# A change to a kernel

A Trainium2 kernel in Tile for eight cores. Each change is traced through the code before it is run; then its result is given, and at the end why.

## The inputs

From the reference program:

~~~python
kernel_name = 'mk_conv_attn_hybrid_d2_conv_nchw384_r4_2e5aeb'
~~~

The reference program's inputs, by name, type and shape, before any split over the cores:

~~~text
x: bfloat16 [32, 96, 32, 32]
L0_conv_qkv_w: bfloat16 [96, 288]
L0_conv_proj_w: bfloat16 [96, 96]
L0_conv_proj_b: bfloat16 [96]
L0_conv_ln_g: bfloat16 [96]
L0_conv_ln_b: bfloat16 [96]
L0_conv_fc1_w: bfloat16 [96, 384]
L0_conv_fc1_b: bfloat16 [384]
L0_conv_fc2_w: bfloat16 [384, 96]
L0_conv_fc2_b: bfloat16 [96]
L1_attn_Wk: bfloat16 [96, 96]
L1_attn_Wq: bfloat16 [96, 96]
L1_attn_Wv: bfloat16 [96, 96]
L1_attn_Wp: bfloat16 [96, 96]
L1_attn_bp: bfloat16 [96]
L1_ffn_W1: bfloat16 [384, 96]
L1_ffn_b1: bfloat16 [384]
L1_ffn_W2: bfloat16 [96, 384]
L1_ffn_b2: bfloat16 [96]
~~~

## The kernel

This version passes the check below.

~~~python
import math
import concourse.bass as bass
from concourse import mybir
from concourse.masks import make_identity
AF = mybir.ActivationFunctionType
ALU = mybir.AluOpType
AX = mybir.AxisListType
BF = mybir.dt.bfloat16
F32 = mybir.dt.float32
ET = mybir.EngineType
C = 96
L = 1024
NW = 4
G8 = [list(range(8))]
EXPSET = "natural_log_exp_and_others"
def input_shard_spec():
    return {}
def blocks(nc, t, bs, val, dtype_fill=0.0):
    n = t.shape[1] // bs
    nc.gpsimd.memset(t, val)
    v = t.rearrange("p (n b) -> p n b", b=bs)
    nc.gpsimd.affine_select(out=v, in_=v, pattern=[[-bs, n], [0, bs]], compare_op=ALU.is_ge, fill=0.0, base=0, channel_multiplier=1)
    nc.gpsimd.affine_select(out=v, in_=v, pattern=[[bs, n], [0, bs]], compare_op=ALU.is_ge, fill=0.0, base=bs - 1, channel_multiplier=-1)
def bins():
    return [
        [(0, 0, 512)],
        [(0, 512, 512)],
        [(1, 128, 512)],
        [(2, 256, 512)],
        [(1, 640, 384), (3, 384, 128)],
        [(2, 768, 256), (6, 768, 256)],
        [(3, 512, 512)],
        [(4, 512, 512)],
        [(5, 640, 384), (7, 896, 128)],
    ]
def kernel(tc, ins, outs):
    nc = tc.nc
    out = outs[0]
    pid = nc.sync.partition_id()
    with (
        tc.sbuf_pool(name="cst", bufs=1) as cst,
        tc.sbuf_pool(name="wk", bufs=2) as wk,
        tc.sbuf_pool(name="w1", bufs=1) as w1,
        tc.sbuf_pool(name="sm", bufs=3) as sm,
        tc.sbuf_pool(name="pt", bufs=6) as ptp,
        tc.psum_pool(name="mp", bufs=3) as mp,
        tc.psum_pool(name="sp", bufs=2) as sp,
        tc.psum_pool(name="op", bufs=1) as opp,
        tc.manual_schedule(engines={ET.Activation, ET.PE, ET.DVE, ET.Pool}),
    ):
        K = Kern(tc, nc, ins, out, pid, cst, wk, w1, sm, ptp, mp, sp, opp)
        K.build()
class Kern:
    def __init__(self, tc, nc, ins, out, pid, cst, wk, w1, sm, ptp, mp, sp, opp):
        self.__dict__.update(locals())
        self.S = {}
    def mtile(self, shape, dt=F32):
        t = self.mp.tile([128, 512] if dt == F32 else [128, 1024], dt, name="mps", tag="m")
        return t
    def consts0(self):
        nc, cst, ins = self.nc, self.cst, self.ins
        self.x = []
        xv = ins["x"].rearrange("b c h w -> b c (h w)")
        for w in range(NW):
            t = cst.tile([C, L], BF, name=f"x{w}")
            self.x.append(t)
        nc.sync.dma_start(self.x[0][:], xv[bass.ds(self.pid, 1)].rearrange("b c f -> (b c) f"))
        def load(name, shape, src, eng=nc.sync):
            t = cst.tile(shape, BF, name=name)
            eng.dma_start(t[:], src)
            return t
        self.qkvw = load("qkvw", [C, 288], ins["L0_conv_qkv_w"][:, :])
        self.fc1w = load("fc1w", [C, 384], ins["L0_conv_fc1_w"][:, :], nc.gpsimd)
        self.fc2w = load("fc2w", [128, 3, C], ins["L0_conv_fc2_w"].rearrange("(k p) c -> p k c", p=128), nc.gpsimd)
        self.projw = load("projw", [C, C], ins["L0_conv_proj_w"][:, :], nc.gpsimd)
        vecs = cst.tile([C, 8], BF, name="vecs")
        for i, n in enumerate(["L0_conv_ln_g", "L0_conv_ln_b", "L0_conv_fc2_b", "L0_conv_proj_b", "L1_attn_bp", "L1_ffn_b2"]):
            nc.gpsimd.dma_start(vecs[:, i : i + 1], ins[n].rearrange("(c o) -> c o", o=1))
        self.fc1b = load("fc1b", [128, 3], ins["L0_conv_fc1_b"].rearrange("(k p) -> p k", p=128), nc.gpsimd)
        self.vecs = vecs
        for w in range(1, NW):
            nc.sync.dma_start(self.x[w][:], xv[bass.ds(self.pid + 8 * w, 1)].rearrange("b c f -> (b c) f"))
        wqkv = cst.tile([C, 3, C], BF, name="wqkv")
        for i, n in enumerate(["L1_attn_Wq", "L1_attn_Wk", "L1_attn_Wv"]):
            nc.sync.dma_start(wqkv[:, i, :], ins[n][:, :])
        self.wqkv = wqkv
        self.wp = load("wp", [C, C], ins["L1_attn_Wp"][:, :])
        self.w1r = load("w1r", [76, 5, C], ins["L1_ffn_W1"][0:380, :].rearrange("(g r) c -> r g c", g=5))
        self.w2r = load("w2r", [C, 384], ins["L1_ffn_W2"][:, :])
        self.w1c = cst.tile([97, 384], BF, name="w1c")
        nc.vector.memset(self.w1c[:], 0.0)
        nc.sync.dma_start(self.w1c[96:97, :], ins["L1_ffn_b1"].rearrange("(o n) -> o n", o=1))
        self.ident = cst.tile([128, 128], BF, name="ident")
        make_identity(nc, self.ident[:])
        self.gnm = cst.tile([C, C], F32, name="gnm")
        blocks(nc, self.gnm[:], 3, 1.0 / 3)
        self.hm = cst.tile([C, C], F32, name="hm")
        blocks(nc, self.hm[:], 12, 2.0 / math.pi)
        self.onec = cst.tile([128, 1], BF, name="onec")
        nc.vector.memset(self.onec[:], 1.0)
        self.cen = cst.tile([C, C], F32, name="cen")
        nc.gpsimd.memset(self.cen[:], -1.0 / C)
        nc.gpsimd.affine_select(out=self.cen[:], in_=self.cen[:], pattern=[[-1, C]], compare_op=ALU.not_equal, fill=1.0 - 1.0 / C, base=0, channel_multiplier=1)
    def consts1(self):
        nc, cst = self.nc, self.cst
        V = nc.vector
        vf = cst.tile([C, 8], F32, name="vf")
        V.tensor_copy(vf[:, 0:6], self.vecs[:, 0:6])
        self.vf = vf
        fc1g = cst.tile([C, 384], F32, name="fc1g")
        V.tensor_scalar(fc1g[:], self.fc1w[:], vf[:, 0:1], None, ALU.mult)
        p = self.mtile(None)
        nc.tensor.matmul(p[:C, 0:384], self.cen[:], fc1g[:], start=True, stop=True)
        self.fc1c = cst.tile([C, 384], BF, name="fc1c")
        V.tensor_copy(self.fc1c[:], p[:C, 0:384])
        p = self.mtile(None)
        for k in range(3):
            nc.tensor.matmul(p[:, k : k + 1], self.fc1w[:, 128 * k : 128 * k + 128], self.vecs[:, 1:2], start=True, stop=True, skip_group_check=True)
        nc.tensor.matmul(p[:C, 4:5], self.projw[:], self.vecs[:, 2:3], start=True, stop=True, skip_group_check=True)
        self.fb = cst.tile([128, 4], F32, name="fb")
        V.tensor_tensor(self.fb[:, 0:3], p[:, 0:3], self.fc1b[:], ALU.add)
        self.b0 = cst.tile([C, 1], F32, name="b0")
        V.tensor_tensor(self.b0[:], p[:C, 4:5], vf[:, 3:4], ALU.add)
        p = self.mtile(None, BF)
        nc.tensor.transpose(p[:C, 0:C], self.qkvw[:, 0:C], self.ident[:C, :C])
        self.wqT = cst.tile([C, C], BF, name="wqT")
        V.tensor_copy(self.wqT[:], p[:C, 0:C])
        p = self.mtile(None, BF)
        for k in range(3):
            nc.tensor.transpose(p[:C, 128 * k : 128 * k + 128], self.fc2w[:, k, :], self.ident[:])
        f2T = cst.tile([C, 384], BF, name="f2T")
        V.tensor_copy(f2T[:], p[:C, 0:384])
        p = self.mtile(None)
        for k in range(3):
            nc.tensor.matmul(p[:, C * k : C * k + C], f2T[:, 128 * k : 128 * k + 128], self.projw[:], start=True, stop=True, skip_group_check=True)
        self.w2p = cst.tile([128, 3, C], BF, name="w2p")
        V.tensor_copy(self.w2p[:].rearrange("p a b -> p (a b)"), p[:, 0:288])
    def consts2(self):
        nc, cst = self.nc, self.cst
        V = nc.vector
        wf = cst.tile([C, 288], F32, name="wf")
        V.tensor_copy(wf[:], self.wqkv[:].rearrange("p a b -> p (a b)"))
        p = self.mtile(None)
        nc.tensor.matmul(p[:C, 0:288], self.cen[:], wf[:], start=True, stop=True)
        self.wpad = cst.tile([C, 2, 2, 6, 32], BF, name="wpad")
        nc.gpsimd.memset(self.wpad[:].rearrange("p a b c d -> p (a b c d)"), 0.0)
        for a in range(2):
            for r in range(2):
                V.tensor_copy(self.wpad[:, a, r, :, 16 * r : 16 * r + 16], p[:C, 96 * a : 96 * a + 96].rearrange("p (j d) -> p j d", d=16))
        self.wv = cst.tile([C, C], BF, name="wv")
        V.tensor_copy(self.wv[:], p[:C, 192:288])
        pm = cst.tile([C, C], F32, name="pm")
        blocks(nc, pm[:], 16, 1.0)
        self.hsel = cst.tile([C, 6], F32, name="hsel")
        V.tensor_reduce(self.hsel[:], pm[:].rearrange("p (h d) -> p h d", d=16), AX.X, ALU.max)
        self.vp = []
        for i in range(2):
            t = cst.tile([128, 48, 17], BF, name=f"vp{i}")
            nc.gpsimd.memset(t[:].rearrange("p a b -> p (a b)"), 1.0)
            self.vp.append(t)
    def consts3(self):
        nc, cst = self.nc, self.cst
        V = nc.vector
        self.identf = cst.tile([128, 128], F32, name="identf")
        V.tensor_copy(self.identf[:], self.ident[:])
        rs = cst.tile([76, 5], F32, name="rs")
        V.tensor_reduce(rs[:], self.w1r[:], AX.X, ALU.add)
        o76 = cst.tile([76, 76], F32, name="o76")
        nc.gpsimd.memset(o76[:], -1.0 / (76 * 96))
        p = self.mtile(None)
        nc.tensor.matmul(p[:76, 0:5], o76[:], rs[:], start=True, stop=True)
        nm = cst.tile([76, 5], F32, name="nm")
        V.tensor_copy(nm[:], p[:76, 0:5])
        s1 = cst.tile([76, 5, C], BF, name="s1")
        for g in range(5):
            nc.scalar.activation(s1[:, g, :], self.w1r[:, g, :], AF.Sign, bias=nm[:, g : g + 1])
        cm = cst.tile([76, 5], F32, name="cm")
        V.tensor_reduce(cm[:], s1[:], AX.X, ALU.add)
        V.tensor_scalar(cm[:], cm[:], 1.0 / C, None, ALU.mult)
        s1c = cst.tile([76, 5, C], BF, name="s1c")
        V.tensor_tensor(s1c[:], s1[:], cm[:].unsqueeze(2).broadcast_to([76, 5, C]), ALU.subtract)
        p = self.mtile(None, BF)
        for g in range(5):
            nc.tensor.transpose(p[:C, 76 * g : 76 * g + 76], s1c[:, g, :], self.ident[:76, :76])
        V.tensor_copy(self.w1c[0:C, 0:380], p[:C, 0:380])
        yield
        rs2 = cst.tile([C, 1], F32, name="rs2")
        V.tensor_reduce(rs2[:], self.w2r[:], AX.X, ALU.add)
        b19 = cst.tile([C, C], F32, name="b19")
        nc.gpsimd.memset(b19[:, 95:96], 0.0)
        blocks(nc, b19[:, 0:95], 19, -1.0 / (19 * 384))
        p = self.mtile(None)
        nc.tensor.matmul(p[:C, 0:1], b19[:], rs2[:], start=True, stop=True)
        nm2 = cst.tile([C, 1], F32, name="nm2")
        V.tensor_copy(nm2[:], p[:C, 0:1])
        s2 = cst.tile([C, 384], BF, name="s2")
        nc.scalar.activation(s2[:], self.w2r[:], AF.Sign, bias=nm2[:])
        self.w2t = cst.tile([128, 3, C], BF, name="w2t")
        p = self.mtile(None, BF)
        for k in range(3):
            nc.tensor.transpose(p[:, C * k : C * k + C], s2[:, 128 * k : 128 * k + 128], self.ident[:C, :C])
        V.tensor_copy(self.w2t[:].rearrange("p a b -> p (a b)"), p[:, 0:288])
        nc.vector.memset(self.w2t[:, :, 95:96], 0.0)
        yield
        self.ones_f = cst.tile([1, 128], F32, name="ones_f")
        V.memset(self.ones_f[:], 1.0)
        self.tn2 = []
        for w in range(NW):
            t = cst.tile([97, L], BF, name=f"tn2_{w}")
            nc.gpsimd.memset(t[96:97, :], 1.0)
            self.tn2.append(t)
        gm = cst.tile([32, 32], F32, name="gm")
        nc.gpsimd.memset(gm[:, 30:32], 0.0)
        blocks(nc, gm[:, 0:30], 6, 1.0)
        gd = nc.dram_tensor("gmask_d", [32, 32], F32)
        nc.sync.dma_start(gd[:, :], gm[:])
        self.gmask = cst.tile([128, 4, 32], F32, name="gmask")
        gv = gd[:, :].rearrange("(w c) n -> c w n", c=8)
        nc.sync.dma_start(self.gmask[:], gv[bass.ds(self.pid, 1)].broadcast_to([128, 4, 32]))
        self.valid = cst.tile([128, 4], F32, name="valid")
        V.tensor_reduce(self.valid[:], self.gmask[:], AX.X, ALU.max)
        self.G = []
        for i in range(2):
            t = cst.tile([1, 32], F32, name=f"G{i}")
            V.memset(t[:], 0.0)
            self.G.append(t)
        yield
    def lnstats(self, src, eps, dst, mode):
        nc, sm, wk = self.nc, self.sm, self.wk
        V = nc.vector
        sq = wk.tile([C, L], BF, name="lnsq", tag="lnsq")
        eng = V if mode == 0 else nc.gpsimd
        for n in range(2):
            sl = slice(512 * n, 512 * n + 512)
            eng.tensor_tensor(sq[:, sl], src[:, sl], src[:, sl], ALU.mult)
        yield
        if mode:
            yield
        p = self.mtile(None)
        for i in range(8):
            nc.tensor.matmul(p[:, i : i + 1], src[:, 128 * i : 128 * i + 128], self.onec[:C, :], start=True, stop=True, skip_group_check=True)
        for i in range(8):
            nc.tensor.matmul(p[:, 8 + i : 9 + i], sq[:, 128 * i : 128 * i + 128], self.onec[:C, :], start=True, stop=True, skip_group_check=True)
        m = sm.tile([128, 16], F32, name="lnm", tag="lnm")
        V.tensor_scalar(m[:], p[:, 0:16], 1.0 / C, None, ALU.mult)
        var = sm.tile([128, 8], F32, name="lnv", tag="lnv")
        V.tensor_tensor(var[:], m[:, 0:8], m[:, 0:8], ALU.mult)
        V.tensor_tensor(var[:], m[:, 8:16], var[:], ALU.subtract)
        V.tensor_scalar(var[:], var[:], 0.0, eps, ALU.max, ALU.add)
        yield
        lv = sm.tile([128, 8], F32, name="lnl", tag="lnl")
        nc.scalar.activation(lv[:], var[:], AF.Ln)
        r = sm.tile([128, 8], BF, name="lnr", tag="lnr")
        nc.scalar.activation(r[:], lv[:], AF.Exp, scale=-0.5)
        if mode:
            self.nd = getattr(self, "nd", 0) + 1
            rd = nc.dram_tensor(f"rstd{self.nd}", [1, L], BF)
            nc.sync.dma_start(rd[:, :].rearrange("o (i p) -> p (o i)", p=128), r[:])
            bc = wk.tile([C, L], BF, name="lnbc", tag="lnbc")
            nc.sync.dma_start(bc[:], rd[:, :].broadcast_to([C, L]))
            for _ in range(4):
                yield
            V.tensor_tensor(dst[0:C, :], src[:], bc[:], ALU.mult)
            yield
            return
        yield
        for n in range(2):
            p = self.mtile(None)
            for i in range(4):
                j = 4 * n + i
                nc.tensor.matmul(p[:C, 128 * i : 128 * i + 128], r[:, j : j + 1].broadcast_to([128, C]), self.ident[:], start=True, stop=True, skip_group_check=True)
            V.tensor_tensor(dst[0:C, 512 * n : 512 * n + 512], src[:, 512 * n : 512 * n + 512], p[:C, :], ALU.mult)
            yield
    def gn(self, w):
        nc, sm = self.nc, self.sm
        V = nc.vector
        x = self.x[w]
        st = sm.tile([C, 2, 6], F32, name="gst", tag="gst")
        for n in range(2):
            V.bn_stats(st[:, n, :], x[:, 512 * n : 512 * n + 512])
        mv = sm.tile([C, 2], F32, name="gmv", tag="gmv")
        V.bn_aggr(mv[:], st[:].rearrange("p a b -> p (a b)"))
        V.scalar_tensor_tensor(mv[:, 1:2], mv[:, 0:1], mv[:, 0:1], mv[:, 1:2], ALU.mult, ALU.add)
        yield
        p = self.mtile(None)
        nc.tensor.matmul(p[:C, 0:2], self.gnm[:], mv[:], start=True, stop=True)
        g = sm.tile([C, 2], F32, name="gg", tag="gg")
        V.tensor_copy(g[:], p[:C, 0:2])
        nv = sm.tile([C, 1], F32, name="gnv", tag="gnv")
        V.scalar_tensor_tensor(nv[:], g[:, 0:1], g[:, 0:1], g[:, 1:2], ALU.mult, ALU.subtract)
        V.tensor_scalar(nv[:], nv[:], -1.0, 0.0, ALU.mult, ALU.max)
        V.tensor_scalar(nv[:], nv[:], 1e-5, None, ALU.add)
        yield
        lv = sm.tile([C, 1], F32, name="glv", tag="glv")
        nc.scalar.activation(lv[:], nv[:], AF.Ln)
        r = sm.tile([C, 1], F32, name="gr", tag="gr")
        nc.scalar.activation(r[:], lv[:], AF.Exp, scale=-0.5)
        xs = self.wk.tile([C, L], BF, name="xs", tag="xs")
        V.tensor_scalar(xs[:], x[:], g[:, 0:1], r[:], ALU.subtract, ALU.mult)
        self.S["xs", w] = xs
        yield
    def l0a(self, w):
        nc, sm, wk = self.nc, self.sm, self.wk
        V, P = nc.vector, nc.gpsimd
        xs = self.S["xs", w]
        qkv = self.w1.tile([128, 8, 288], BF, name="qkv", tag="qkv")
        for i in range(8):
            p = self.mtile(None)
            nc.tensor.matmul(p[:, 0:288], xs[:, 128 * i : 128 * i + 128], self.qkvw[:], start=True, stop=True)
            V.tensor_copy(qkv[:, i, :], p[:, 0:288])
            if i % 2:
                yield
        sq = self.w1.tile([128, 8, 192], BF, name="sqk", tag="sqk")
        for h in range(2):
            P.tensor_tensor(sq[:, 4 * h : 4 * h + 4, :], qkv[:, 4 * h : 4 * h + 4, 0:192], qkv[:, 4 * h : 4 * h + 4, 0:192], ALU.mult)
        yield
        n2 = sm.tile([128, 8, 16], F32, name="n2", tag="n2")
        for h in range(2):
            V.tensor_reduce(n2[:, 4 * h : 4 * h + 4, :], sq[:, 4 * h : 4 * h + 4, :].rearrange("p t (h d) -> p (t h) d", d=12), AX.X, ALU.add)
        yield
        ln = sm.tile([128, 8, 16], F32, name="nln", tag="nln")
        nc.scalar.activation(ln[:], n2[:], AF.Ln)
        qn = sm.tile([128, 8, 8], F32, name="qn", tag="qn")
        rk = sm.tile([128, 8, 8], F32, name="rk", tag="rk")
        nc.scalar.activation(rk[:], ln[:, :, 8:16], AF.Exp, scale=-0.5)
        nc.scalar.activation(qn[:], ln[:, :, 0:8], AF.Exp, scale=0.5)
        yield
        kn = self.w1.tile([128, 8, C], BF, name="kn", tag="kn")
        vq = self.w1.tile([128, 8, C], BF, name="vq", tag="vq")
        def bc(t):
            return t[:].unsqueeze(3).broadcast_to([128, 8, 8, 12])
        for t, src, r in ((kn, qkv[:, :, 96:192], rk), (vq, qkv[:, :, 192:288], qn)):
            for i in range(0, 8, 4):
                P.tensor_tensor(
                    t[:, i : i + 4, :].rearrange("p t (h d) -> p (t h) d", d=12),
                    src[:, i : i + 4, :].rearrange("p t (h d) -> p t h d", d=12),
                    r[:, i : i + 4, :].unsqueeze(3).broadcast_to([128, 4, 8, 12]),
                    ALU.mult,
                )
        yield
        p = self.mtile(None)
        for i in range(8):
            nc.tensor.matmul(p[:C, 0:C], kn[:, i, :], qkv[:, i, 192:288], start=(i == 0), stop=(i == 7))
        abd = sm.tile([C, C], BF, name="abd", tag="abd")
        V.tensor_tensor(abd[:], p[:C, 0:C], self.hm[:], ALU.mult)
        p = self.mtile(None)
        nc.tensor.matmul(p[:C, 0:C], self.wqT[:], abd[:], start=True, stop=True)
        M = sm.tile([C, C], BF, name="Mq", tag="Mq")
        V.tensor_copy(M[:], p[:C, 0:C])
        yield
        o = self.w1.tile([128, 8, C], BF, name="o0", tag="o0")
        osq = self.w1.tile([128, 8, C], BF, name="osq", tag="osq")
        on2 = sm.tile([128, 8, 8], F32, name="on2", tag="on2")
        for n in range(2):
            p = self.mtile(None)
            for i in range(4):
                j = 4 * n + i
                nc.tensor.matmul(p[:, C * i : C * i + C], xs[:, 128 * j : 128 * j + 128], M[:], start=True, stop=True, skip_group_check=True)
            sl = slice(4 * n, 4 * n + 4)
            V.tensor_tensor(o[:, sl, :], p[:, 0:384].rearrange("p (a b) -> p a b", b=C), vq[:, sl, :], ALU.add)
            P.tensor_tensor(osq[:, sl, :], o[:, sl, :], o[:, sl, :], ALU.mult)
            V.tensor_reduce(on2[:, sl, :], osq[:, sl, :].rearrange("p t (h d) -> p (t h) d", d=12), AX.X, ALU.add)
            yield
        ln2 = sm.tile([128, 8, 8], F32, name="oln", tag="oln")
        nc.scalar.activation(ln2[:], on2[:], AF.Ln)
        ro = sm.tile([128, 8, 8], F32, name="ro", tag="ro")
        nc.scalar.activation(ro[:], ln2[:], AF.Exp, scale=-0.5)
        oh = self.w1.tile([128, 8, C], BF, name="oh", tag="oh")
        yield
        for i in range(0, 8, 4):
            P.tensor_tensor(
                oh[:, i : i + 4, :].rearrange("p t (h d) -> p (t h) d", d=12),
                o[:, i : i + 4, :].rearrange("p t (h d) -> p t h d", d=12),
                ro[:, i : i + 4, :].unsqueeze(3).broadcast_to([128, 4, 8, 12]),
                ALU.mult,
            )
        yield
        p = self.mtile(None, BF)
        for i in range(8):
            nc.tensor.transpose(p[:C, 128 * i : 128 * i + 128], oh[:, i, :], self.ident[:])
        oT = wk.tile([C, L], BF, name="oT", tag="oT")
        V.tensor_copy(oT[:], p[:C, :])
        self.S["oT", w] = oT
        yield
    def silu(self, w):
        nc = self.nc
        hs = self.wk.tile([128, 3, L], BF, name="hs", tag="hs")
        xr = self.S["xr", w]
        for k in range(3):
            for n in range(2):
                sl = slice(512 * n, 512 * n + 512)
                p = self.mtile(None)
                nc.tensor.matmul(p[:], self.fc1c[:, 128 * k : 128 * k + 128], xr[:, sl], start=True, stop=True)
                nc.scalar.activation(hs[:, k, sl], p[:], AF.Silu, bias=self.fb[:, k : k + 1])
        self.S["hs", w] = hs
    def expset(self):
        self.nc.scalar.preload_act_table_set(EXPSET)
    def l0b(self, w):
        nc = self.nc
        V = nc.vector
        hs, oT = self.S["hs", w], self.S["oT", w]
        x1 = self.cst.tile([C, L], BF, name=f"x1_{w}")
        for n in range(2):
            sl = slice(512 * n, 512 * n + 512)
            p = self.mtile(None)
            nc.tensor.matmul(p[:C, :], self.projw[:], oT[:, sl], start=True, stop=False)
            for k in range(3):
                nc.tensor.matmul(p[:C, :], self.w2p[:, k, :], hs[:, k, sl], start=False, stop=(k == 2))
            V.scalar_tensor_tensor(x1[:, sl], p[:C, :], self.b0[:], self.x[w][:, sl], ALU.add, ALU.add)
            yield
        self.S["x1", w] = x1
    def pre(self, w):
        nc, wk = self.nc, self.wk
        V, P = nc.vector, nc.gpsimd
        x1 = self.S["x1", w]
        tn = wk.tile([C, L], BF, name="tn", tag="tn")
        yield from self.lnstats(x1, 1e-5, tn, 0 if w == 0 else 1)
        vt = wk.tile([128, 8, C], BF, name="vt", tag="vt")
        for n in range(2):
            p = self.mtile(None)
            for i in range(4):
                j = 4 * n + i
                nc.tensor.matmul(p[:, C * i : C * i + C], tn[:, 128 * j : 128 * j + 128], self.wv[:], start=True, stop=True, skip_group_check=True)
            V.tensor_copy(vt[:, 4 * n : 4 * n + 4, :], p[:, 0:384].rearrange("p (a b) -> p a b", b=C))
            yield
        vd = nc.dram_tensor(f"vd{w}", [6144, 16], BF)
        nc.sync.dma_start(vd[:, :].rearrange("(i p j) d -> p i (j d)", p=128, j=6), vt[:])
        vp = self.vp[w % 2]
        nc.sync.dma_start(vp[:, :, 0:16], vd[:, :].rearrange("(b p) d -> p b d", p=128))
        yield
        res = []
        for a in range(2):
            dst = wk.tile([C, L], BF, name="qk%d" % a, tag="qk%d" % a)
            for n in range(2):
                p = self.mtile(None)
                first = [True] * 3
                for j in range(6):
                    for r in range(2):
                        for g in range(3):
                            h = 2 * g + r
                            lo, hi = 1024 * h + 512 * n, 1024 * h + 512 * n + 512
                            t0 = -((j - lo) // 6)
                            t1 = -((j - hi) // 6)
                            p0 = 6 * t0 + j - lo
                            cnt = t1 - t0
                            nc.tensor.matmul(
                                p[32 * g : 32 * g + 32, p0 : p0 + 6 * (cnt - 1) + 1 : 6],
                                self.wpad[:, a, r, j, :],
                                tn[:, t0:t1],
                                start=first[g],
                                stop=(j == 5 and r == 1),
                                skip_group_check=True,
                            )
                            first[g] = False
                V.tensor_copy(dst[:, 512 * n : 512 * n + 512], p[:C, :])
                yield
            res.append(dst)
        yield
        km = wk.tile([C, 6, L], BF, name="km", tag="km")
        for h in range(6):
            V.tensor_scalar(km[:, h, :], res[1][:], self.hsel[:, h : h + 1], None, ALU.mult)
            if h % 2:
                yield
        self.S["q", w], self.S["k", w], self.S["vp", w] = res[0], km, vp
        yield
    def bin_list(self):
        rows = bins()
        return [(w, pair, bi, row) for w in range(NW) for pair in ((0, 1), (2, 3), (4, 5)) for bi, row in enumerate(rows)]
    def qk(self, job):
        nc = self.nc
        w, pair, bi, row = job
        q, ks = self.S["q", w], self.S["k", w]
        s = self.sp.tile([128, 2, 512], F32, name="S", tag="S")
        for hh, h in enumerate(pair):
            off = 0
            for kb, t0, wd in row:
                nc.tensor.matmul(
                    s[:, hh, off : off + wd],
                    ks[:, h, 128 * kb : 128 * kb + 128],
                    q[:, t0 : t0 + wd],
                    start=True,
                    stop=True,
                    skip_group_check=True,
                )
                off += wd
        return s
    def ex(self, job, s):
        nc = self.nc
        w, pair, bi, row = job
        pt = self.ptp.tile([128, 2, 512], BF, name="pt", tag="pt")
        nc.scalar.activation(pt[:], s[:], AF.Exp, scale=C**-0.5)
        off = 0
        for kb, t0, wd in row:
            if t0 == 128 * kb:
                d = pt[:, :, off : off + 128]
                nc.gpsimd.affine_select(out=d, in_=d, pattern=[[0, 2], [1, 128]], compare_op=ALU.is_ge, fill=0.0, base=0, channel_multiplier=-1)
            off += wd
        return pt
    def pv(self, job, pt):
        nc = self.nc
        V = nc.vector
        w, pair, bi, row = job
        vp = self.S["vp", w]
        first = bi == 0
        if first:
            self.ot = self.opp.tile([128, 512], F32, name="ot", tag="ot")
            if pair[0] == 0:
                self.S["op", w] = self.wk.tile([128, 48, 16], BF, name="opos", tag="opos")
        ot, op = self.ot, self.S["op", w]
        lst = []
        off = 0
        for kb, t0, wd in row:
            for c in range(wd // 128):
                lst.append((t0 // 128 + c == kb, kb, t0 // 128 + c, off + 128 * c))
            off += wd
        lst.sort()
        for dg, kb, qb, o in lst:
            for hh, h in enumerate(pair):
                s = 8 * hh + qb
                nc.tensor.matmul(
                    ot[:, 17 * s : 17 * s + 17],
                    pt[:, hh, o : o + 128],
                    vp[:, 8 * h + kb, :],
                    start=first,
                    stop=True,
                    skip_group_check=True,
                )
                first = False
        if bi == 8:
            ov = ot[:, 0:272].rearrange("p (a b) -> p a b", b=17)
            rc = self.sm.tile([128, 16], F32, name="rc", tag="rc")
            V.reciprocal(rc[:], ov[:, :, 16])
            h = pair[0]
            V.tensor_tensor(op[:, 8 * h : 8 * h + 16, :], ov[:, :, 0:16], rc[:].unsqueeze(2).broadcast_to([128, 16, 16]), ALU.mult)
    def post(self, w):
        nc, wk = self.nc, self.wk
        V = nc.vector
        for _ in range(3 if w < 3 else 0):
            yield
        od = nc.dram_tensor(f"od{w}", [6144, 16], BF)
        nc.sync.dma_start(od[:, :].rearrange("(b p) d -> p b d", p=128), self.S["op", w][:])
        ot = wk.tile([128, 8, C], BF, name="otok", tag="otok")
        nc.sync.dma_start(ot[:], od[:, :].rearrange("(i p j) d -> p i (j d)", p=128, j=6))
        for _ in range(4):
            yield
        p = self.mtile(None, BF)
        for i in range(8):
            nc.tensor.transpose(p[:C, 128 * i : 128 * i + 128], ot[:, i, :], self.ident[:])
        oT = wk.tile([C, L], BF, name="oT1", tag="oT")
        V.tensor_copy(oT[:], p[:C, :])
        yield
        t2 = self.cst.tile([C, L], BF, name=f"t2_{w}")
        for n in range(2):
            sl = slice(512 * n, 512 * n + 512)
            p = self.mtile(None)
            nc.tensor.matmul(p[:C, :], self.wp[:], oT[:, sl], start=True, stop=True)
            V.scalar_tensor_tensor(t2[:, sl], p[:C, :], self.vf[:, 4:5], self.S["x1", w][:, sl], ALU.add, ALU.add)
            yield
        self.S["t2", w] = t2
    def exch(self, mx, parts, which, w):
        nc, sm, tc = self.nc, self.sm, self.tc
        V = nc.vector
        p = self.mtile(None)
        nc.tensor.transpose(p[0:1, 0:parts], mx[0:parts, 0:1], self.identf[0:parts, 0:parts])
        m = self.cst.tile([1, 1], F32, name=f"xm{which}{w}")
        V.tensor_reduce(m[:], p[0:1, 0:parts], AX.X, ALU.max)
        g = self.cst.tile([1, 8], F32, name=f"xg{which}{w}")
        with tc.collective(replica_groups=G8, shared_outs=[g[:]], sems=1) as cc:
            (recv,) = cc.sems
            inc = cc.remote_dma_broadcast_einops(g[:], m[:], remote_sem=recv, repeat="R p f -> S p (R f)")
            cc.wait_inc(recv, inc, acquire=[g[:]])
        self.S["g", which, w] = g
    def gamma(self, which, w):
        nc, sm = self.nc, self.sm
        V = nc.vector
        lo, hi = {0: (0, 1), 1: (0, 2), 2: (1, 2), 3: (3, 3)}[w]
        G = self.G[which]
        for v in range(lo, hi + 1):
            if ("cp", which, v) not in self.S:
                V.tensor_copy(G[:, 8 * v : 8 * v + 8], self.S["g", which, v][:])
                self.S["cp", which, v] = 1
        n = 8 * (hi - lo + 1)
        p = self.mtile(None)
        nc.tensor.matmul(p[:, 0:n], self.ones_f[:], G[:, 8 * lo : 8 * hi + 8], start=True, stop=True)
        t = sm.tile([128, 32], F32, name="gt", tag="gt")
        V.tensor_tensor(t[:, 0:n], p[:, 0:n], self.gmask[:, w, 8 * lo : 8 * hi + 8], ALU.mult)
        g = sm.tile([128, 4], F32, name="gk", tag="gk")
        V.tensor_reduce(g[:, 0:1], t[:, 0:n], AX.X, ALU.max)
        V.tensor_scalar(g[:, 1:2], g[:, 0:1], 1e-5, None, ALU.add)
        V.tensor_scalar(g[:, 0:1], g[:, 0:1], 1e-30, None, ALU.max)
        V.reciprocal(g[:, 2:4], g[:, 0:2])
        V.tensor_scalar(g[:, 2:3], g[:, 2:3], 128.0 - 1e-5, None, ALU.mult)
        V.tensor_scalar(g[:, 3:4], g[:, 3:4], 128.0, None, ALU.mult)
        k = self.cst.tile([128, 1], F32, name=f"k{which}{w}")
        V.tensor_tensor(k[:], g[:, 2:3], g[:, 3:4], ALU.min)
        V.tensor_tensor(k[:], k[:], self.valid[:, w : w + 1], ALU.mult)
        return k
    def ffa(self, w):
        nc, sm = self.nc, self.sm
        V, P = nc.vector, nc.gpsimd
        t2 = self.S["t2", w]
        tn2 = self.tn2[w]
        yield from self.lnstats(t2, 1e-5, tn2, 0 if w == 3 else 1)
        mx = sm.tile([128, 8], F32, name="mx", tag="mx")
        for k in range(3):
            for n in range(2):
                p = self.mtile(None)
                nc.tensor.matmul(p[:], self.w1c[:, 128 * k : 128 * k + 128], tn2[:, 512 * n : 512 * n + 512], start=True, stop=True)
                V.tensor_reduce(mx[:, 2 * k + n : 2 * k + n + 1], p[:], AX.X, ALU.max, apply_absolute_value=True)
            yield
        V.tensor_reduce(mx[:, 6:7], mx[:, 0:6], AX.X, ALU.max)
        self.exch(mx[:, 6:7], 128, 0, w)
        yield
    def ffg(self, w):
        nc = self.nc
        k1 = self.gamma(0, w)
        h = self.wk.tile([128, 3, L], BF, name="hf", tag="hs")
        for k in range(3):
            for n in range(2):
                sl = slice(512 * n, 512 * n + 512)
                p = self.mtile(None)
                nc.tensor.matmul(p[:], self.w1c[:, 128 * k : 128 * k + 128], self.tn2[w][:, sl], start=True, stop=True)
                nc.scalar.activation(h[:, k, sl], p[:], AF.Gelu, scale=k1[:])
        self.S["h", w] = h
    def ffb(self, w):
        nc, sm = self.nc, self.sm
        V = nc.vector
        h = self.S["h", w]
        y = self.cst.tile([C, L], F32, name=f"y{w}")
        mx = sm.tile([128, 8], F32, name="mx2", tag="mx")
        for n in range(2):
            sl = slice(512 * n, 512 * n + 512)
            p = self.mtile(None)
            for k in range(3):
                nc.tensor.matmul(p[:C, :], self.w2t[:, k, :], h[:, k, sl], start=(k == 0), stop=(k == 2))
            nc.scalar.activation(y[:, sl], p[:C, :], AF.Identity, bias=self.vf[:, 5:6])
            V.tensor_reduce(mx[:C, n : n + 1], y[:, sl], AX.X, ALU.max, apply_absolute_value=True)
            yield
        V.tensor_reduce(mx[:C, 2:3], mx[:C, 0:2], AX.X, ALU.max)
        self.exch(mx[:, 2:3], C, 1, w)
        self.S["y", w] = y
        yield
    def ffc(self, w):
        nc, tc = self.nc, self.tc
        V = nc.vector
        k2 = self.gamma(1, w)
        yield
        fin = self.wk.tile([C, L], BF, name="fin", tag="fin")
        V.scalar_tensor_tensor(fin[:], self.S["y", w][:], k2[:C, :], self.S["t2", w][:], ALU.mult, ALU.add)
        yield
        every = self.w1.tile([C, 8, L], BF, name="every", tag="every")
        with tc.collective(replica_groups=G8, shared_outs=[every[:]], sems=1) as cc:
            (recv,) = cc.sems
            inc = cc.remote_dma_broadcast_einops(every[:], fin[:], remote_sem=recv, repeat="R p f -> S p R f")
            cc.wait_inc(recv, inc, acquire=[every[:]])
        nc.sync.dma_start(self.out[8 * w : 8 * w + 8].rearrange("b c h w -> c b (h w)"), every[:])
        yield
    def one(self, f, *a):
        f(*a)
        yield
    def seq(self, *gens):
        for g in gens:
            yield from g
    def rr(self, *gens):
        gens = [g for g in gens]
        while gens:
            for g in list(gens):
                try:
                    yield next(g)
                except StopIteration:
                    gens.remove(g)
    def run(self, g):
        for _ in g:
            pass
    def l0(self, w, *cluster):
        def mlp():
            xr = self.wk.tile([C, L], BF, name="xr", tag="xr")
            self.S["xr", w] = xr
            yield from self.lnstats(self.S["xs", w], 1e-5, xr, 0 if w == 0 else 1)
        return self.seq(
            self.gn(w),
            self.rr(self.l0a(w), mlp()),
            self.one(self.cluster, w, *cluster),
            self.l0b(w),
            self.one(self.consts2) if w == 0 else iter(()),
            self.pre(w),
        )
    def cluster(self, w, *ffg):
        for f in ffg:
            self.ffg(f)
        if w is not None:
            self.silu(w)
        self.expset()
    def build(self):
        one, seq, rr = self.one, self.seq, self.rr
        self.expset()
        self.consts0()
        self.consts1()
        self.run(self.l0(0))
        jobs = self.bin_list()
        sides = {
            0: (lambda: rr(self.consts3(), self.l0(1)), 51),
            1: (lambda: rr(seq(self.post(0), self.ffa(0)), self.l0(2)), 67),
            2: (lambda: rr(seq(self.post(1), self.ffa(1)), seq(self.l0(3, 0), self.ffb(0))), 70),
            3: (lambda: seq(self.post(2), self.ffa(2), one(self.cluster, None, 1, 2), rr(seq(self.ffb(1), self.ffc(0)), seq(self.ffb(2), self.ffc(1)))), 40),
        }
        s_next = self.qk(jobs[0])
        prev = None
        side, rate, acc = None, 0, 0.0
        self.cnt = 0
        def step(amount):
            nonlocal acc, side
            acc += amount
            while acc >= 1:
                acc -= 1
                if side is not None:
                    try:
                        next(side)
                        self.cnt += 1
                    except StopIteration:
                        side = None
        for i, job in enumerate(jobs):
            w = job[0]
            if i % 27 == 0:
                mk, n = sides[w]
                side, rate, acc = mk(), n / 25.0, 0.0
                self.cnt = 0
            s = s_next
            if i % 27 == 26 and side is not None:
                for _ in side:
                    self.cnt += 1
                print("LEFT wave", w, self.cnt)
                side = None
            if i + 1 < len(jobs):
                s_next = self.qk(jobs[i + 1])
            step(rate / 2)
            pt = self.ex(job, s)
            step(rate / 2)
            if prev is not None:
                self.pv(*prev)
            prev = (job, pt)
        self.pv(*prev)
        self.run(seq(self.post(3), self.ffa(3), self.ffc(2), one(self.ffg, 3), self.ffb(3), self.ffc(3)))
~~~

## The check

Each version is built for the chip and then run in the instruction-level simulator with its race detector on. The run must end, and the outputs must be finite and agree with the reference within bounds. A version can fail by a data race, a semaphore race, a deadlock, NaN or inf, wrong values, a read of memory that it has not written, or a refusal by the build. The simulator fills memory that was never written with NaN and refuses most reads of bytes that still belong to an earlier tile. Tile gives a tile its slot at its first write; tiles of one tag take their slots in the order in which the code first writes them, while other ready work may be reordered; a deadlock over slots is found when the kernel is built. The race detector takes semaphore waits and drains, with what follows from them, as order. Queue order serves between TensorE's matmuls and transposes, except in the row-tile case below; on another engine it does not order a compute instruction's write after an earlier compute instruction's read, whatever the distance. It also counts as data races, when nothing orders them, two engines on one PSUM bank and 32-partition quadrant, reads included; two matmuls from different row tiles of one tiling mode into one bank and quadrant; and two Pool instructions in which different Q7 cores both read or both write the same 16 partitions, the cores being counted from each operand's start partition. A wait on an engine's compute instruction covers its earlier compute instructions. Most reads of SBUF or PSUM bytes last written under another tensor's name are refused, padding included.

## Change 1, to the kernel above

~~~diff
--- before.py
+++ after.py
@@ -43,20 +43,36 @@
         tc.sbuf_pool(name="w1", bufs=1) as w1,
         tc.sbuf_pool(name="sm", bufs=3) as sm,
         tc.sbuf_pool(name="pt", bufs=6) as ptp,
-        tc.psum_pool(name="mp", bufs=3) as mp,
+        tc.psum_pool(name="mp", bufs=2) as mp,
+        tc.psum_pool(name="mq", bufs=1) as mq,
         tc.psum_pool(name="sp", bufs=2) as sp,
         tc.psum_pool(name="op", bufs=1) as opp,
-        tc.manual_schedule(engines={ET.Activation, ET.PE, ET.DVE, ET.Pool}),
     ):
-        K = Kern(tc, nc, ins, out, pid, cst, wk, w1, sm, ptp, mp, sp, opp)
+        K = Kern(tc, nc, ins, out, pid, cst, wk, w1, sm, ptp, mp, mq, sp, opp)
         K.build()
 class Kern:
-    def __init__(self, tc, nc, ins, out, pid, cst, wk, w1, sm, ptp, mp, sp, opp):
+    def __init__(self, tc, nc, ins, out, pid, cst, wk, w1, sm, ptp, mp, mq, sp, opp):
         self.__dict__.update(locals())
         self.S = {}
-    def mtile(self, shape, dt=F32):
-        t = self.mp.tile([128, 512] if dt == F32 else [128, 1024], dt, name="mps", tag="m")
-        return t
+        self.fence = None
+        self.since = []
+    def mtile(self, shape, dt=F32, b=False):
+        pool = self.mq if b else self.mp
+        return pool.tile([128, 512] if dt == F32 else [128, 1024], dt, name="mps", tag="m")
+    def after(self, inst, *befores):
+        for b in befores:
+            self.tc.add_manual_dep(inst.ins, b.ins.name, mybir.DependencyInfo(mybir.DependencyClass.NoSync, mybir.DependencyReason.DATA), reason="act table")
+    def act(self, *a, **kw):
+        i = self.nc.scalar.activation(*a, **kw)
+        if self.fence is not None:
+            self.after(i, self.fence)
+        self.since.append(i)
+        return i
+    def actc(self, *a, **kw):
+        i = self.nc.scalar.activation(*a, **kw)
+        self.after(i, *self.since)
+        self.since = [i]
+        return i
     def consts0(self):
         nc, cst, ins = self.nc, self.cst, self.ins
         self.x = []
@@ -153,7 +169,14 @@
         blocks(nc, pm[:], 16, 1.0)
         self.hsel = cst.tile([C, 6], F32, name="hsel")
         V.tensor_reduce(self.hsel[:], pm[:].rearrange("p (h d) -> p h d", d=16), AX.X, ALU.max)
-        self.vp = []
+        self.vp, self.qz, self.kz = [], [], []
+        for i in range(2):
+            q = cst.tile([128, L], BF, name=f"qz{i}")
+            nc.gpsimd.memset(q[96:128, :], 0.0)
+            k = cst.tile([128, 6, L], BF, name=f"kz{i}")
+            nc.gpsimd.memset(k[96:128, :, :].rearrange("p a b -> p (a b)"), 0.0)
+            self.qz.append(q)
+            self.kz.append(k)
         for i in range(2):
             t = cst.tile([128, 48, 17], BF, name=f"vp{i}")
             nc.gpsimd.memset(t[:].rearrange("p a b -> p (a b)"), 1.0)
@@ -173,7 +196,7 @@
         V.tensor_copy(nm[:], p[:76, 0:5])
         s1 = cst.tile([76, 5, C], BF, name="s1")
         for g in range(5):
-            nc.scalar.activation(s1[:, g, :], self.w1r[:, g, :], AF.Sign, bias=nm[:, g : g + 1])
+            self.act(s1[:, g, :], self.w1r[:, g, :], AF.Sign, bias=nm[:, g : g + 1])
         cm = cst.tile([76, 5], F32, name="cm")
         V.tensor_reduce(cm[:], s1[:], AX.X, ALU.add)
         V.tensor_scalar(cm[:], cm[:], 1.0 / C, None, ALU.mult)
@@ -194,7 +217,7 @@
         nm2 = cst.tile([C, 1], F32, name="nm2")
         V.tensor_copy(nm2[:], p[:C, 0:1])
         s2 = cst.tile([C, 384], BF, name="s2")
-        nc.scalar.activation(s2[:], self.w2r[:], AF.Sign, bias=nm2[:])
+        self.act(s2[:], self.w2r[:], AF.Sign, bias=nm2[:])
         self.w2t = cst.tile([128, 3, C], BF, name="w2t")
         p = self.mtile(None, BF)
         for k in range(3):
@@ -225,7 +248,7 @@
             V.memset(t[:], 0.0)
             self.G.append(t)
         yield
-    def lnstats(self, src, eps, dst, mode):
+    def lnstats(self, src, eps, dst, mode, b=False):
         nc, sm, wk = self.nc, self.sm, self.wk
         V = nc.vector
         sq = wk.tile([C, L], BF, name="lnsq", tag="lnsq")
@@ -236,7 +259,7 @@
         yield
         if mode:
             yield
-        p = self.mtile(None)
+        p = self.mtile(None, b=b)
         for i in range(8):
             nc.tensor.matmul(p[:, i : i + 1], src[:, 128 * i : 128 * i + 128], self.onec[:C, :], start=True, stop=True, skip_group_check=True)
         for i in range(8):
@@ -249,9 +272,9 @@
         V.tensor_scalar(var[:], var[:], 0.0, eps, ALU.max, ALU.add)
         yield
         lv = sm.tile([128, 8], F32, name="lnl", tag="lnl")
-        nc.scalar.activation(lv[:], var[:], AF.Ln)
+        self.act(lv[:], var[:], AF.Ln)
         r = sm.tile([128, 8], BF, name="lnr", tag="lnr")
-        nc.scalar.activation(r[:], lv[:], AF.Exp, scale=-0.5)
+        self.act(r[:], lv[:], AF.Exp, scale=-0.5)
         if mode:
             self.nd = getattr(self, "nd", 0) + 1
             rd = nc.dram_tensor(f"rstd{self.nd}", [1, L], BF)
@@ -265,7 +288,7 @@
             return
         yield
         for n in range(2):
-            p = self.mtile(None)
+            p = self.mtile(None, b=b)
             for i in range(4):
                 j = 4 * n + i
                 nc.tensor.matmul(p[:C, 128 * i : 128 * i + 128], r[:, j : j + 1].broadcast_to([128, C]), self.ident[:], start=True, stop=True, skip_group_check=True)
@@ -292,9 +315,9 @@
         V.tensor_scalar(nv[:], nv[:], 1e-5, None, ALU.add)
         yield
         lv = sm.tile([C, 1], F32, name="glv", tag="glv")
-        nc.scalar.activation(lv[:], nv[:], AF.Ln)
+        self.act(lv[:], nv[:], AF.Ln)
         r = sm.tile([C, 1], F32, name="gr", tag="gr")
-        nc.scalar.activation(r[:], lv[:], AF.Exp, scale=-0.5)
+        self.act(r[:], lv[:], AF.Exp, scale=-0.5)
         xs = self.wk.tile([C, L], BF, name="xs", tag="xs")
         V.tensor_scalar(xs[:], x[:], g[:, 0:1], r[:], ALU.subtract, ALU.mult)
         self.S["xs", w] = xs
@@ -319,11 +342,11 @@
             V.tensor_reduce(n2[:, 4 * h : 4 * h + 4, :], sq[:, 4 * h : 4 * h + 4, :].rearrange("p t (h d) -> p (t h) d", d=12), AX.X, ALU.add)
         yield
         ln = sm.tile([128, 8, 16], F32, name="nln", tag="nln")
-        nc.scalar.activation(ln[:], n2[:], AF.Ln)
+        self.act(ln[:], n2[:], AF.Ln)
         qn = sm.tile([128, 8, 8], F32, name="qn", tag="qn")
         rk = sm.tile([128, 8, 8], F32, name="rk", tag="rk")
-        nc.scalar.activation(rk[:], ln[:, :, 8:16], AF.Exp, scale=-0.5)
-        nc.scalar.activation(qn[:], ln[:, :, 0:8], AF.Exp, scale=0.5)
+        self.act(rk[:], ln[:, :, 8:16], AF.Exp, scale=-0.5)
+        self.act(qn[:], ln[:, :, 0:8], AF.Exp, scale=0.5)
         yield
         kn = self.w1.tile([128, 8, C], BF, name="kn", tag="kn")
         vq = self.w1.tile([128, 8, C], BF, name="vq", tag="vq")
@@ -362,9 +385,9 @@
             V.tensor_reduce(on2[:, sl, :], osq[:, sl, :].rearrange("p t (h d) -> p (t h) d", d=12), AX.X, ALU.add)
             yield
         ln2 = sm.tile([128, 8, 8], F32, name="oln", tag="oln")
-        nc.scalar.activation(ln2[:], on2[:], AF.Ln)
+        self.act(ln2[:], on2[:], AF.Ln)
         ro = sm.tile([128, 8, 8], F32, name="ro", tag="ro")
-        nc.scalar.activation(ro[:], ln2[:], AF.Exp, scale=-0.5)
+        self.act(ro[:], ln2[:], AF.Exp, scale=-0.5)
         oh = self.w1.tile([128, 8, C], BF, name="oh", tag="oh")
         yield
         for i in range(0, 8, 4):
@@ -387,14 +410,16 @@
         hs = self.wk.tile([128, 3, L], BF, name="hs", tag="hs")
         xr = self.S["xr", w]
         for k in range(3):
+            p = self.sp.tile([128, 2, 512], F32, name="S", tag="S")
             for n in range(2):
-                sl = slice(512 * n, 512 * n + 512)
-                p = self.mtile(None)
-                nc.tensor.matmul(p[:], self.fc1c[:, 128 * k : 128 * k + 128], xr[:, sl], start=True, stop=True)
-                nc.scalar.activation(hs[:, k, sl], p[:], AF.Silu, bias=self.fb[:, k : k + 1])
+                nc.tensor.matmul(p[:, n, :], self.fc1c[:, 128 * k : 128 * k + 128], xr[:, 512 * n : 512 * n + 512], start=True, stop=True)
+            self.actc(hs[:, k, :], p[:].rearrange("p a b -> p (a b)"), AF.Silu, bias=self.fb[:, k : k + 1])
         self.S["hs", w] = hs
     def expset(self):
-        self.nc.scalar.preload_act_table_set(EXPSET)
+        i = self.nc.scalar.preload_act_table_set(EXPSET)
+        self.after(i, *self.since)
+        self.since = [i]
+        self.fence = i
     def l0b(self, w):
         nc = self.nc
         V = nc.vector
@@ -430,7 +455,7 @@
         yield
         res = []
         for a in range(2):
-            dst = wk.tile([C, L], BF, name="qk%d" % a, tag="qk%d" % a)
+            dst = wk.tile([C, L], BF, name="ktmp", tag="ktmp") if a else self.qz[w % 2]
             for n in range(2):
                 p = self.mtile(None)
                 first = [True] * 3
@@ -452,13 +477,13 @@
                                 skip_group_check=True,
                             )
                             first[g] = False
-                V.tensor_copy(dst[:, 512 * n : 512 * n + 512], p[:C, :])
+                V.tensor_copy(dst[:C, 512 * n : 512 * n + 512], p[:C, :])
                 yield
             res.append(dst)
         yield
-        km = wk.tile([C, 6, L], BF, name="km", tag="km")
+        km = self.kz[w % 2]
         for h in range(6):
-            V.tensor_scalar(km[:, h, :], res[1][:], self.hsel[:, h : h + 1], None, ALU.mult)
+            V.tensor_scalar(km[:C, h, :], res[1][:], self.hsel[:, h : h + 1], None, ALU.mult)
             if h % 2:
                 yield
         self.S["q", w], self.S["k", w], self.S["vp", w] = res[0], km, vp
@@ -488,7 +513,7 @@
         nc = self.nc
         w, pair, bi, row = job
         pt = self.ptp.tile([128, 2, 512], BF, name="pt", tag="pt")
-        nc.scalar.activation(pt[:], s[:], AF.Exp, scale=C**-0.5)
+        self.act(pt[:], s[:], AF.Exp, scale=C**-0.5)
         off = 0
         for kb, t0, wd in row:
             if t0 == 128 * kb:
@@ -543,7 +568,7 @@
         nc.sync.dma_start(ot[:], od[:, :].rearrange("(i p j) d -> p i (j d)", p=128, j=6))
         for _ in range(4):
             yield
-        p = self.mtile(None, BF)
+        p = self.mtile(None, BF, b=w < 3)
         for i in range(8):
             nc.tensor.transpose(p[:C, 128 * i : 128 * i + 128], ot[:, i, :], self.ident[:])
         oT = wk.tile([C, L], BF, name="oT1", tag="oT")
@@ -552,7 +577,7 @@
         t2 = self.cst.tile([C, L], BF, name=f"t2_{w}")
         for n in range(2):
             sl = slice(512 * n, 512 * n + 512)
-            p = self.mtile(None)
+            p = self.mtile(None, b=w < 3)
             nc.tensor.matmul(p[:C, :], self.wp[:], oT[:, sl], start=True, stop=True)
             V.scalar_tensor_tensor(t2[:, sl], p[:C, :], self.vf[:, 4:5], self.S["x1", w][:, sl], ALU.add, ALU.add)
             yield
@@ -560,7 +585,7 @@
     def exch(self, mx, parts, which, w):
         nc, sm, tc = self.nc, self.sm, self.tc
         V = nc.vector
-        p = self.mtile(None)
+        p = self.mtile(None, b=w < 3)
         nc.tensor.transpose(p[0:1, 0:parts], mx[0:parts, 0:1], self.identf[0:parts, 0:parts])
         m = self.cst.tile([1, 1], F32, name=f"xm{which}{w}")
         V.tensor_reduce(m[:], p[0:1, 0:parts], AX.X, ALU.max)
@@ -580,7 +605,7 @@
                 V.tensor_copy(G[:, 8 * v : 8 * v + 8], self.S["g", which, v][:])
                 self.S["cp", which, v] = 1
         n = 8 * (hi - lo + 1)
-        p = self.mtile(None)
+        p = self.mtile(None, b=w < 3)
         nc.tensor.matmul(p[:, 0:n], self.ones_f[:], G[:, 8 * lo : 8 * hi + 8], start=True, stop=True)
         t = sm.tile([128, 32], F32, name="gt", tag="gt")
         V.tensor_tensor(t[:, 0:n], p[:, 0:n], self.gmask[:, w, 8 * lo : 8 * hi + 8], ALU.mult)
@@ -600,11 +625,11 @@
         V, P = nc.vector, nc.gpsimd
         t2 = self.S["t2", w]
         tn2 = self.tn2[w]
-        yield from self.lnstats(t2, 1e-5, tn2, 0 if w == 3 else 1)
+        yield from self.lnstats(t2, 1e-5, tn2, 0 if w == 3 else 1, w < 3)
         mx = sm.tile([128, 8], F32, name="mx", tag="mx")
         for k in range(3):
             for n in range(2):
-                p = self.mtile(None)
+                p = self.mtile(None, b=w < 3)
                 nc.tensor.matmul(p[:], self.w1c[:, 128 * k : 128 * k + 128], tn2[:, 512 * n : 512 * n + 512], start=True, stop=True)
                 V.tensor_reduce(mx[:, 2 * k + n : 2 * k + n + 1], p[:], AX.X, ALU.max, apply_absolute_value=True)
             yield
@@ -616,11 +641,10 @@
         k1 = self.gamma(0, w)
         h = self.wk.tile([128, 3, L], BF, name="hf", tag="hs")
         for k in range(3):
+            p = self.sp.tile([128, 2, 512], F32, name="S", tag="S")
             for n in range(2):
-                sl = slice(512 * n, 512 * n + 512)
-                p = self.mtile(None)
-                nc.tensor.matmul(p[:], self.w1c[:, 128 * k : 128 * k + 128], self.tn2[w][:, sl], start=True, stop=True)
-                nc.scalar.activation(h[:, k, sl], p[:], AF.Gelu, scale=k1[:])
+                nc.tensor.matmul(p[:, n, :], self.w1c[:, 128 * k : 128 * k + 128], self.tn2[w][:, 512 * n : 512 * n + 512], start=True, stop=True)
+            self.actc(h[:, k, :], p[:].rearrange("p a b -> p (a b)"), AF.Gelu, scale=k1[:])
         self.S["h", w] = h
     def ffb(self, w):
         nc, sm = self.nc, self.sm
@@ -630,10 +654,10 @@
         mx = sm.tile([128, 8], F32, name="mx2", tag="mx")
         for n in range(2):
             sl = slice(512 * n, 512 * n + 512)
-            p = self.mtile(None)
+            p = self.mtile(None, b=w < 3)
             for k in range(3):
                 nc.tensor.matmul(p[:C, :], self.w2t[:, k, :], h[:, k, sl], start=(k == 0), stop=(k == 2))
-            nc.scalar.activation(y[:, sl], p[:C, :], AF.Identity, bias=self.vf[:, 5:6])
+            self.act(y[:, sl], p[:C, :], AF.Identity, bias=self.vf[:, 5:6])
             V.tensor_reduce(mx[:C, n : n + 1], y[:, sl], AX.X, ALU.max, apply_absolute_value=True)
             yield
         V.tensor_reduce(mx[:C, 2:3], mx[:C, 0:2], AX.X, ALU.max)
~~~

### Trace

1. Hunks in order.
- Pools: `mp` goes from 3 to 2 buffers, a new `mq` has 1, and the `manual_schedule` context is removed.
- `mtile` gains `b`, choosing `mq`. New `after`, `act` and `actc` add NoSync edges through `self.fence` and `self.since`.
- `consts2`: new `qz` [128, 1024] and `kz` [128, 6, 1024], two each, with rows 96:128 set to zero.
- `consts3`, `lnstats`, `gn`, `l0a`, `ex`, `ffb`: `nc.scalar.activation` becomes `self.act`.
- `silu`, `ffg`: the PSUM tile comes from `sp`, tag "S", [128, 2, 512]; one `actc` covers both halves.
- `expset`: is ordered after `since` and becomes the fence.
- `pre`: q goes to `qz[w % 2]`, k to `ktmp`, the masked k to `kz[w % 2]`.
- `post`, `exch`, `gamma`, `ffa`, `ffb`: `b=w < 3`.

2. PSUM space. `mp` takes 2 banks, `mq` 1, `sp` 2 × 2 = 4 (two 512-element fp32 halves are 4 KiB), `op` 1. That is 8 banks, exactly the 8 of 2 KiB that the Trainium skill's PSUM page gives. Each matmul in `silu` writes `p[:, n, :]`, 512 fp32 in one bank, so the one-bank limit holds. SBUF: the old `qk0` and `km` (2 × 2 KiB and 2 × 12 KiB) become `qz` and `kz` of equal size, and `qk1` becomes `ktmp`; no growth.

3. Are rows 96:128 of `q` and `ks` written before `qk` reads all 128? `nc.gpsimd.memset(q[96:128, :], 0.0)` and the `kz` memset cover them; rows 0:96 come from `dst[:C, ...]` and `km[:C, h, :]`. `l0` runs `one(self.consts2)` before `self.pre(0)`, so the names exist. The extra rows add 0 × 0. Wave 2 rewriting `qz[0]` follows wave 0's reads by tracked dependencies on the same tile. Closed.

4. Is the one-buffer `mq` a hazard? In `post`, the tile `p` is transposed into, then copied out by `V.tensor_copy(oT[:], p[:C, :])`, before the next `b` tile is written. In `exch`, `p` is reduced into `m` before anything else. In `gamma`, `t` takes the product at once. Every `b` tile's reader precedes the next `b` tile in code, and no reader needs a later tile. Nothing found here.

5. Tag "S" now has two kinds of user and two slots. In the main loop the order per job is: `s = s_next`, `s_next = self.qk(jobs[i + 1])`, `step(rate / 2)`, `pt = self.ex(job, s)`, `step(rate / 2)`. During the first step both slots are taken: one by job i, whose only reader `ex` has not been traced, one by job i+1. During the second step job i's reader is already traced.

6. Question: what if `cluster` runs in a first step? `silu`'s first `p` is first written after the tile of job i+1, in tag order, so it needs job i's slot or job i+1's to be released. The readers are `ex(i)` and `ex(i+1)`. Both are `self.act(...)`, which does `self.after(i, self.fence)`. By then `cluster` has ended with `self.expset()`, so the fence is the new table load, itself `after(i, *self.since)`, where `since` holds the last `actc`. Each `actc` is after the previous one and needs its matmuls, which need `p`'s slot. The chain is closed: slot ← `ex(i)` ← fence ← Silu ← matmul into `p` ← slot. If instead `cluster` falls in the second step, `ex(i)` is in `since` before the Silu, so its slot frees and can serve the three tiles in turn. The half decides.

7. Counting wave 0. Side 0 is `rr(self.consts3(), self.l0(1))` with n = 51, so `rate / 2` = 1.02 per step. `consts3` yields 3 times. `l0(1)`: `gn` yields 3. `l0a` yields 4 in the qkv loop, then after `sq`, `n2`, the activations, `kn`/`vq` and `M` (9), 2 in the `o` loop (11), after `oh` is made, after its multiply, and at the end: 14. `mlp` with mode 1 yields 1 + 1 + 1 + 4 + 1 = 8. The inner `rr` gives 22. `one(self.cluster, 1)` runs on the way to yield 3 + 22 + 1 = 26 of `l0(1)`.

8. Mapping to calls of `next(side)`. `consts3` takes calls 1, 3, 5; `l0(1)` takes 2, 4, 6. In call 7 `consts3` stops without a yield and `l0` gives its fourth. Hence yield k ≥ 4 falls on call k + 3, and `cluster` on call 29.

9. Mapping to steps. After m steps, floor(1.02 m) calls have been made: m = 1 gives 1, m = 14 gives 14 (14.28), m = 28 gives 28 (28.56), m = 29 gives 29 (29.58). Step 29 is odd, hence the first step of i = 14. At that point "S" holds jobs 14 and 15, and `ex(14)` comes afterwards, with the new fence. The cycle of step 6 is met.

10. Can reordering save it? Without `manual_schedule` ready work may be moved, but `ex(14)` is held by an explicit edge to the fence, so it cannot be hoisted above the Silu. The Silu matmuls cannot take a slot ahead of jobs 14 and 15, since first writes of a tag keep code order. `ex(13)` only freed the slot that job 15 took. Reading `after`'s edge the other way would put earlier activations behind later ones, against their data dependencies, which is no escape.

11. Other waves. Wave 1: `post(0)` gives 10 yields and `ffa(0)` 12, so `cluster` is on call 48; 1.34 × 35 = 46.9 and 1.34 × 36 = 48.24, so step 36, a second step, which is harmless. Wave 2: also call 48, at 1.4 per step; 34 steps give 47, step 35 reaches it: a first step again, with both `ffg(0)` and `silu(3)` asking for "S". Wave 3: call 23 at 0.8 per step is step 29, again a first step. The fault would recur even if wave 0 were miscounted by one.

12. The first cluster, in `self.run(self.l0(0))`, meets no `qk` tile, and its three "S" tiles rotate freely.

13. Weighing: the new operands, the zero rows and the PSUM total hold. What remains is the slot cycle at job 14, fixed by the emission order and the explicit edges, so present on every schedule and to be found while the kernel is built. The forecast is a deadlock over the slots of tag "S".

Verdict before the run: it deadlocks (chance of passing: 5 in 100).

### Result

The version deadlocked.

~~~text
concourse.bass_interp.DeadlockException: Deadlock detected!
Tile S_1078 (needed by I-1079, InstMatmult from kernel.py::415) is waiting for a slot of tag 'S' (without tag= or offset=, a tile's tag is its name) of pool 'sp' (bufs=2); all of that tag's slots are held by S_1045, S_1074.
If the tiles on a line above must be live at the same time, raise bufs= for their tag or give some of them another tag.
Core 0, ins I-1080, InstMatmult from kernel.py::415 deadlocked waiting for instruction I-1079, InstMatmult from kernel.py::415 to start in instruction I-1080
Core 0, ins I-1081, InstActivation from kernel.py::72 deadlocked waiting for instruction I-1080, InstMatmult from kernel.py::415 to complete in instruction I-1081
Core 0, ins I-1081, InstActivation from kernel.py::72 deadlocked waiting for instruction I-1079, InstMatmult from kernel.py::415 to complete in instruction I-1081
Core 0, ins I-1083, InstMatmult from kernel.py::415 deadlocked waiting for instruction I-1079, InstMatmult from kernel.py::415 to start in instruction I-1083
Core 0, ins I-1085, InstActivation from kernel.py::72 deadlocked waiting for instruction I-1081, InstActiv
~~~

## Trying a fix

Steps 6 and 9 found this. Tile S_1078 is the first "S" tile of `silu`, written by I-1079 and I-1080 and read by I-1081; holders S_1045 and S_1074 are likely jobs 14 and 15. The repair must emit `ex` before either `step`, since a cluster may fall in both.

~~~diff
--- before.py
+++ after.py
@@ -758,6 +758,6 @@
             if i + 1 < len(jobs):
                 s_next = self.qk(jobs[i + 1])
+            pt = self.ex(job, s)
             step(rate / 2)
-            pt = self.ex(job, s)
             step(rate / 2)
             if prev is not None:
~~~

At every step only job i+1 still owes its `ex`, so the three or more cluster tiles take turns in the other slot, in all waves. A drain at `i % 27 == 26` precedes the next `qk`, so one slot is free there too. Calls per iteration stay the same, so `post` still reads `opos` after its last `pv`. The remaining risk is a fault hidden by the deadlock, from free reordering without `manual_schedule`; this looks smaller than the gain. Chance of passing: 77 in 100.

The patched version passed the check.

The run confirms that emitting `ex(job, s)` before both halves ends the slot ring; it shows no second fault, and the patched version was not run on a chip. The patch cures the fault for the check and keeps the change whole. It gives up side work emitted between `qk` of the next job and `ex`. "The repair must emit `ex`" is too strong: admitting clusters only in the second `step` would serve too.

## Why change 1 failed

Rule: first writes of one tag follow code order, and an explicit edge holds against every reordering, so a tile must not wait for a slot whose reader is ordered behind that tile's own use. The first half comes from the check's slot rule, the second from `after`. Before the change `silu` and `ffg` took tag "m" through `mtile`, tag "S" held only score tiles, and no cluster tile waited for a slot that a score's Exp had to free.

On a chip. The build stops while the instructions are being ordered, so no program exists and nothing reaches a chip.

The trace in hindsight. Steps 5 and 6 decided it, and step 9 placed it at job 14 by count; the message prints no job number, but the count of 29 calls recounts correctly. The printed message breaks off before any line on a score's Exp or the table load; that link of the ring comes from the code, and the passing patch bears it out. The result settles step 10: no reordering escaped. Step 11's claims about later waves were not tested, since the build stopped before them and the patched version no longer emits a cluster in that gap. Step 4's view that `mq` is harmless is supported by the patched version, which keeps it.

To carry over. When new tiles join a tag that a software-pipelined loop fills ahead, count the slots held by tiles whose readers are not yet traced at each point where the new tiles may be emitted, and follow any added ordering edge from those later readers back to the new tiles.
